# A change to a kernel

A Trainium2 kernel in raw Bass. Each change is traced through the code before it is run; then its result is given, and at the end why.

## The inputs

From the reference program:

~~~python
kernel_name = 'mk_macaron_d2_jaxref_r8_c3f962'
~~~

The reference program's inputs, by name, type and shape:

~~~text
L0_attn_x: float32 [16, 256, 128]
L0_attn_norm1_w: float32 [128]
L0_attn_Wx: float32 [128, 128]
L0_attn_Wy: float32 [128, 128]
L0_attn_conv_w: float32 [4, 128]
L0_attn_conv_b: float32 [128]
L0_attn_Wi: float32 [128, 128]
L0_attn_Wa: float32 [128, 128]
L0_attn_lam: float32 [128]
L0_attn_Wo: float32 [128, 128]
L0_attn_norm2_w: float32 [128]
L0_attn_Wg: float32 [128, 512]
L0_attn_Wu: float32 [128, 512]
L0_attn_Wd: float32 [512, 128]
L0_ffn_weight_q: int8 [128, 128]
L0_ffn_weight_scale: float32 [128]
L0_ffn_bias: float32 [128]
L1_attn_Wq: float32 [128, 128]
L1_attn_bq: float32 [128]
L1_attn_Wk: float32 [128, 128]
L1_attn_bk: float32 [128]
L1_attn_Wv: float32 [128, 128]
L1_attn_bv: float32 [128]
L1_attn_Wg: float32 [128, 128]
L1_attn_bg: float32 [128]
L1_attn_Wo: float32 [128, 128]
L1_attn_bo: float32 [128]
L1_ffn_Wg_s: float32 [256, 128]
L1_ffn_Wu_s: float32 [256, 128]
L1_ffn_Wd_s: float32 [128, 256]
L1_ffn_Wg: float32 [8, 256, 128]
L1_ffn_Wu: float32 [8, 256, 128]
L1_ffn_Wd: float32 [8, 128, 256]
L1_ffn_Wr: float32 [8, 128]
L1_ffn_rb: float32 [8]
~~~

## The kernel

This version passes the check below. Parts that the changes do not touch are left out, as marked.

~~~python
from contextlib import ExitStack
import concourse.bass as bass
from concourse import mybir
ALU = mybir.AluOpType
ACT = mybir.ActivationFunctionType
AX = mybir.AxisListType
# ... lines 7 to 12 stand in the diff
GROUP = 512
TILES = GROUP // P
GROUPS = TOKENS // GROUP
PAIRS = GROUPS // 2
SEQS = GROUP // S
HID = 512
HJ = HID // P
TAPS = 4
# ... lines 21 to 26 stand in the diff
C_CONST = 8.0
N1W, CW0, CB, LAM, N2W, BQ, BK, BG = 0, 1, 5, 6, 7, 8, 9, 10
# ... lines 29 to 44 stand in the diff
        rows = sb("rows", [P, NROWS])
        w_sq = sb("w_sq", [P, 5, P])
        w_gu = sb("w_gu", [P, 2, HID])
        w_dn = sb("w_dn", [P, HJ, P])
        a_sq = sb("a_sq", [P, 5, P])
# ... lines 50 to 59 stand in the diff
        wx_n = sb("wx_n", [P, 2, P])
        wgu_n = sb("wgu_n", [P, 2, HID])
# ... lines 62 to 65 left out
        def two(name, shape, dt=F32):
            return [sb(f"{name}{h}", shape, dt) for h in range(2)]
# ... lines 68 to 75 left out
        xn = two("xn", [P, TILES, P])
        xt = two("xt", [P, GROUP])
# ... lines 78 to 84 left out
        tt = two("tt", [P, TILES, P])
# ... lines 86 to 91 left out
        bufE = two("bufE", [P, GROUP])
        h1 = two("h1", [P, TILES, P])
# ... lines 94 to 99 stand in the diff
        tseg2 = two("tseg2", [P, GROUP // 2])
        probs = two("probs", [P, TILES, E_ROUTED])
# ... lines 102 to 109 stand in the diff
        s_load = sem("s_load")
        s_load2 = sem("s_load2")
        s_act_sp = sem("s_act_sp")
        s_const = sem("s_const")
        s_pool_const = sem("s_pool_const")
        s_act_const = sem("s_act_const")
        s_stats = sem("s_stats")
        s_mom = sem("s_mom"); s_mean = sem("s_mean")
        s_mv = sem("s_mv")
# ... lines 119 to 121 left out
        s_x = sem("s_x")
        s_xtr = sem("s_xtr")
        s_xt = sem("s_xt")
# ... lines 125 to 127 left out
        s_xb = sem("s_xb"); s_xp = sem("s_xp"); s_r2a = sem("s_r2a"); s_r2b = sem("s_r2b"); s_r2 = sem("s_r2")
        s_t = sem("s_t"); s_ttr = sem("s_ttr"); s_tx = sem("s_tx")
        s_conv = sem("s_conv"); s_y = sem("s_y"); s_gates = sem("s_gates"); s_sig = sem("s_sig")
        s_a = sem("s_a"); s_a2 = sem("s_a2"); s_om = sem("s_om"); s_sq = sem("s_sq"); s_ix = sem("s_ix")
        s_b = sem("s_b"); s_scan = sem("s_scan"); s_yb = sem("s_yb"); s_hy = sem("s_hy")
        s_mix = sem("s_mix"); s_h1 = sem("s_h1"); s_ss = sem("s_ss"); s_s2a = sem("s_s2a"); s_s2 = sem("s_s2")
        s_u = sem("s_u"); s_utr = sem("s_utr"); s_ut = sem("s_ut"); s_fg = sem("s_fg"); s_fu = sem("s_fu")
        s_gelu = sem("s_gelu"); s_hid = sem("s_hid"); s_ffn = sem("s_ffn"); s_xh = sem("s_xh")
        s_qkg = sem("s_qkg"); s_v = sem("s_v"); s_qk = sem("s_qk"); s_vb = sem("s_vb")
# ... lines 137 to 149 stand in the diff
            return buf[:, :].rearrange("p (b s) -> p b s", b=SEQS)
        def n(i, h, ph=0):
            return 2 * i + (h + 1 + GROUPS * ph)
# ... lines 153 to 156 left out
        def transposes(pe, ps, src, idn):
            for t in range(TILES):
                m = pe.transpose(ps[:, t * P:(t + 1) * P], src[:, t, :], idn)
# ... lines 160 to 167 stand in the diff
            for h in range(2):
                dve.wait_ge(s_stats, n(i, h, ph))
                dve.tensor_tensor(msum[h][:, :], stats[h][:, :, 1], stats[h][:, :, 4], ALU.add)
                dve.tensor_tensor(mdif[h][:, :], stats[h][:, :, 1], stats[h][:, :, 4], ALU.subtract)
                dve.tensor_tensor(m2[h][:, :], stats[h][:, :, 2], stats[h][:, :, 5], ALU.add).then_inc(s_mom, 1)
            for h in range(2):
                dve.wait_ge(s_mom, n(i, h, ph))
# ... lines 175 to 187 left out
        def ln_gpsimd(pool, i, ph):
            for h in range(2):
                pool.wait_ge(s_mv, n(i, h, ph))
                pool.tensor_tensor(ve[h][:, :], var[h][:, :], ln_eps[:, :], ALU.add).then_inc(s_ve, 1)
                pool.wait_ge(s_ve, n(i, h, ph))
                pool.tensor_tensor(rstd[h][:, :], ve[h][:, :], neg_half[:, :], ALU.pow).then_inc(s_rstd, 1)
# ... lines 194 to 224 stand in the diff
                dve.wait_ge(s_xn, n(i, h, ph))
                dve.tensor_reduce(amax[h][:, :], xn[h][:, :, :], AX.X, ALU.max,
                                  apply_absolute_value=True).then_inc(s_amax, 1)
            for h in range(2):
                dve.wait_ge(s_amax, n(i, h, p))
                dve.tensor_scalar(qs[h][:, :], amax[h][:, :], Q_EPS, 1.0 / 127.0, ALU.max, ALU.mult).then_inc(s_qs, 1)
# ... lines 231 to 325 left out
        def l0_gpsimd(pool, i, ph):
# ... lines 327 to 344 left out
            for h in range(2):
                pool.wait_ge(s_ss, n(i, h))
                pool.tensor_tensor(ss[h][:, :], ss[h][:, :], rms_eps[:, :], ALU.add).then_inc(s_s2a, 1)
                pool.wait_ge(s_s2a, n(i, h))
                pool.tensor_tensor(r2[h][:, :], ss[h][:, :], neg_half[:, :], ALU.pow).then_inc(s_s2, 1)
            for h in range(2):
                pool.wait_ge(s_h1, n(i, h))
                pool.tensor_tensor(xg(i, h), xg(i, h), h1[h][:, :, :], ALU.add).then_inc(s_xh, 1)
# ... lines 353 to 359 stand in the diff
            for h in range(2):
                pe.matmul(pb(h, 2)[:, :], wx_n[:, 1, :], xt[h][:, :], start=True, stop=True).then_inc(s_y, 1)
            for h in range(2):
                pe.wait_ge(s_conv, i * (2 * PAD) + (2 * (PAD - 1) + h + 1))
                pe.matmul(pb(h, 3)[:, :], w_sq[:, 3, :], xc[h][:, :, :], start=True, stop=True)
                pe.matmul(pb(h, 0)[:, :], w_sq[:, 2, :], xc[h][:, :, :], start=True, stop=True).then_inc(s_gates, 1)
            for h in range(2):
                pe.wait_ge(s_hy, n(i, h))
# ... lines 368 to 374 stand in the diff
                    if j >= 2:
                        pe.wait_ge(s_gelu, i * (2 * HJ) + (2 * (j - 2) + h + 1))
# ... lines 377 to 423 left out
        def route_vector(dve, i, p, ph):
# ... lines 425 to 436 left out
            for h in range(2):
                dve.wait_ge(s_cmp, n(i, h, p))
                dve.tensor_tensor(eq[h][:, :, :, :], eq[h][:, :, :, :],
                                  lower[:, None, :, :].to_broadcast([P, TILES, E_ROUTED, E_ROUTED]),
                                  ALU.mult).then_inc(s_cml, 1)
            for h in range(2):
                dve.wait_ge(s_cml, n(i, h, p))
                dve.tensor_tensor(gt[h][:, :, :, :], gt[h][:, :, :, :], eq[h][:, :, :, :], ALU.add).then_inc(s_cms, 1)
            for h in range(2):
                dve.wait_ge(s_cms, n(i, h, p))
# ... lines 447 to 534 stand in the diff
        def gla_vector(dve, i, ph):
            ln_vector(dve, i, ph)
            for h in range(2):
                dve.wait_ge(s_v, n(i, h))
                dve.tensor_tensor(hid[h][:, 0, :].rearrange("p (t d) -> p t d", t=TILES),
                                  pb(h, 0)[:, :].rearrange("p (t d) -> p t d", t=TILES),
                                  rows[:, None, R_BV:R_BV + P].to_broadcast([P, TILES, P]), ALU.add).then_inc(s_vb, 1)
# ... lines 542 to 580 left out
        def gla_gpsimd(pool, i, ph):
            ln_gpsimd(pool, i, ph)
            for h in range(2):
                pool.wait_ge(s_xn, n(i, h, ph))
                pool.tensor_tensor(xg(i, h), xg(i, h), rows[:, None, R_BO:R_BO + P].to_broadcast([P, TILES, P]),
                                   ALU.add).then_inc(s_xbo, 1)
# ... lines 587 to 632 left out
        def gla_scalar(act, i):
            xt_scalar(act, i, 1)
            for h in range(2):
# ... lines 636 to 638 left out
                act.activation(tseg[h][:, :], pb(h, 3)[:, :], ACT.Sigmoid, bias=cols[:, BG:BG + 1]).then_inc(s_qk, 1)
            for h in range(2):
                act.wait_ge(s_cross, n(i, h))
                act.activation(across[h][:, :, :], pb(h, 0)[:, 0:SEQS * P].rearrange("p (b c) -> p b c", b=SEQS),
                               ACT.Copy).then_inc(s_cc, 1)
# ... lines 644 to 659 stand in the diff
            dve.tensor_scalar(wx_n[:, :, :], w_sq[:, 0:2, :], cols[:, N1W:N1W + 1], None, ALU.mult)
            dve.tensor_scalar(wgu_n[:, :, :], w_gu[:, :, :], cols[:, N2W:N2W + 1], None, ALU.mult).then_inc(s_const, 1)
            dve.wait_ge(s_act_const, 1)
            dve.tensor_scalar(sp[:, 3:4], cols[:, LAM:LAM + 1], 0.0, sp[:, 2:3], ALU.max, ALU.add).then_inc(s_const, 1)
            dve.wait_ge(s_const, 2)
# ... lines 665 to 687 stand in the diff
            pool.wait_ge(s_pool_const, 1)
            pool.wait_ge(s_const, 1)
            with pool.Fori(0, PAIRS) as i:
                quant_gpsimd(pool, i, 0, 0)
            with pool.Fori(0, PAIRS) as i:
                l0_gpsimd(pool, i, 1)
            with pool.Fori(0, PAIRS) as i:
# ... lines 695 to 704 stand in the diff
            with pe.Fori(0, PAIRS) as i:
                quant_tensor(pe, i, 0)
            with pe.Fori(0, PAIRS) as i:
                l0_tensor(pe, i)
            with pe.Fori(0, PAIRS) as i:
                quant_tensor(pe, i, 1)
# ... lines 711 to 731 stand in the diff
            act.activation(sp[:, 1:2], sp[:, 0:1], ACT.Exp, scale=-1.0).then_inc(s_act_sp, 1)
            act.wait_ge(s_act_sp, 2)
            act.activation(sp[:, 2:3], sp[:, 1:2], ACT.Ln, bias=1.0).then_inc(s_act_const, 1)
            act.wait_ge(s_const, 3)
            with act.Fori(0, PAIRS) as i:
                quant_scalar(act, i, 0)
            with act.Fori(0, PAIRS) as i:
                l0_scalar(act, i)
            with act.Fori(0, PAIRS) as i:
# ... lines 741 to 754 stand in the diff
    from concourse.bass_utils import run_bass_kernel_spmd as run
    v = {k: np.asarray(a) for k, a in inputs.items()}
    c = np.ascontiguousarray
    def across(*vectors):
# ... lines 759 to 767 stand in the diff
        w = 1 << lv
        col = np.arange(64)[None, :] // w
# ... lines 770 to 776 stand in the diff
        "cols_in": np.stack([v["L0_attn_norm1_w"], *v["L0_attn_conv_w"], v["L0_attn_conv_b"], v["L0_attn_lam"],
                             v["L0_attn_norm2_w"], v["L1_attn_bq"], v["L1_attn_bk"], v["L1_attn_bg"]], axis=1),
# ... lines 779 to 781 left out
        "l0_dn": v["L0_attn_Wd"].reshape(HJ, P, D).transpose(1, 0, 2),
        "l1_sq": np.stack([v["L1_attn_" + k] for k in ("Wq", "Wk", "Wv", "Wg", "Wo")], axis=1),
# ... lines 784 to 798 stand in the diff
    got = r.results[0]["out"]
    return c(got.reshape(P, PAIRS, 2, TILES, D).transpose(1, 2, 3, 0, 4).reshape(B, S, D))
~~~

## The check

Each version is built for the chip and then run in the instruction-level simulator with its race detector on. The run must end, and the outputs must be finite and agree with the reference within bounds. A version can fail by a data race, a semaphore race, a deadlock, NaN or inf, wrong values, a read of memory that it has not written, or a refusal by the build. The simulator fills memory that was never written with NaN and refuses most reads of bytes that still belong to an earlier tile. The race detector takes semaphore waits and drains, with what follows from them, as order. Queue order serves between TensorE's matmuls and transposes, except in the row-tile case below; on another engine it does not order a compute instruction's write after an earlier compute instruction's read, whatever the distance. It also counts as data races, when nothing orders them, two engines on one PSUM bank and 32-partition quadrant, reads included; two matmuls from different row tiles of one tiling mode into one bank and quadrant; and two Pool instructions in which different Q7 cores both read or both write the same 16 partitions, the cores being counted from each operand's start partition. A wait on an engine's compute instruction covers its earlier compute instructions. Most reads of SBUF or PSUM bytes last written under another tensor's name are refused, padding included.

## Change 1, to the kernel above

~~~diff
--- before.py
+++ after.py
@@ -7,6 +7,7 @@
 F32 = mybir.dt.float32
 BF16 = mybir.dt.bfloat16
 I32 = mybir.dt.int32
+U8 = mybir.dt.uint8
 P = 128
 B, S, D = 16, 256, 128
 TOKENS = B * S
@@ -21,6 +22,12 @@
 PAD = TAPS - 1
 E_ROUTED, E_ALL, INNER = 8, 9, 256
 IJ = INNER // P
+SHARED = E_ROUTED
+TOP_K = 2
+NT = TOP_K * TOKENS // P + E_ROUTED
+REGION = TOKENS + P
+BLK = 4
+NB = NT // BLK
 LEVELS = 7
 LN_EPS, RMS_EPS, Q_EPS = 1e-5, 1e-6, 1e-6
 MAGIC = 1.5 * 2.0 ** 23
@@ -29,16 +36,42 @@
 NCOLS = 11
 R_WS, R_QB, R_BV, R_BO, R_RB = 0, P, 2 * P, 3 * P, 4 * P
 NROWS = 4 * P + E_ROUTED
+K_ID, K_BEFORE, K_LOWER, K_REGION, K_PAD, K_J, K_J128 = 0, P, 2 * P, 2 * P + 64, 2 * P + 72, 2 * P + 80, 2 * P + 80 + NT
+NCONST = 2 * P + 80 + 2 * NT
 def macaron_kernel(nc, x_in, wq64, cols_in, rows_in, l0_sq, l0_gu, l0_dn, l1_sq, moe_gu, moe_dn, moe_r,
-                   ident_in, masks_in, lower_in, out):
+                   consts_in, masks_in, rows_by_expert, rows_done, out):
     with ExitStack() as ctx:
         def sb(name, shape, dt=F32):
             return ctx.enter_context(nc.sbuf_tensor(name, shape, dt))
         def sem(name):
             return ctx.enter_context(nc.semaphore(name))
+        ctx.enter_context(nc.allow_low_precision(reason="whole numbers below 2^24"))
         x = sb("x", [P, PAIRS, 2, GROUP])
-        xt_all = sb("xt_all", [P, PAIRS, 2, GROUP])
-        cw = sb("cw", [P, PAIRS, 2, TILES * E_ALL])
+        first2 = sb("first2", [P, PAIRS, 2, TOP_K * TILES * E_ROUTED])
+        place = sb("place", [P, PAIRS, 2, TILES * E_ROUTED])
+        score = sb("score", [P, PAIRS, 2, TOP_K * TILES])
+        gidx = sb("gidx", [P, PAIRS, 2, TOP_K * TILES], I32)
+        carry = [sb(f"carry{h}", [P, E_ROUTED]) for h in range(2)]
+        cnt = sb("cnt", [P, E_ROUTED])
+        tl = sb("tl", [P, 4, E_ROUTED])
+        tiles_e = sb("tiles_e", [P, E_ROUTED])
+        cum = sb("cum", [P, E_ROUTED])
+        start_row = sb("start_row", [P, E_ROUTED])
+        padidx = sb("padidx", [P, E_ROUTED], I32)
+        cmp = sb("cmp", [P, NT, E_ROUTED])
+        cmpt = sb("cmpt", [P, NT, E_ROUTED])
+        etabf = sb("etabf", [P, NT])
+        stab = sb("stab", [P, NT])
+        rtabf = sb("rtabf", [P, NT])
+        etab = sb("etab", [P, NB, BLK], I32)
+        rtab = sb("rtab", [P, NB, BLK], I32)
+        comp = sb("comp", [P, PAIRS * 2, TILES * E_ROUTED])
+        comp2 = sb("comp2", [P, PAIRS * 2, TOP_K, TILES * E_ROUTED])
+        zeros = sb("zeros", [P, P])
+        ones8 = sb("ones8", [P, E_ROUTED])
+        half8 = sb("half8", [P, TOP_K * TILES])
+        ones_bf = sb("ones_bf", [P, P], BF16)
+        before_bf = sb("before_bf", [P, P], BF16)
         wq_int = sb("wq_int", [P, P, 2], I32)
         wq = sb("wq", [P, P], BF16)
         cols = sb("cols", [P, NCOLS])
@@ -50,10 +83,12 @@
         e_gu = sb("e_gu", [P, E_ALL, 2, INNER])
         e_dn = sb("e_dn", [P, E_ALL, IJ, P])
         w_r = sb("w_r", [P, E_ROUTED])
-        ident = sb("ident", [P, P])
+        consts = sb("consts", [P, NCONST])
+        ident = consts[:, K_ID:K_ID + P]
         ident_bf = sb("ident_bf", [P, P], BF16)
-        masks = sb("masks", [P, (LEVELS - 1) * 256 + GROUP], I32)
-        lower = sb("lower", [P, E_ROUTED, E_ROUTED])
+        masks = sb("masks", [P, (LEVELS - 1) * 256 + GROUP], U8)
+        lower = consts[:, K_LOWER:K_LOWER + 64].rearrange("p (e j) -> p e j", e=E_ROUTED)
+        region = consts[:, K_REGION:K_REGION + E_ROUTED]
         neg_half = sb("neg_half", [P, TILES])
         ln_eps = sb("ln_eps", [P, TILES])
         rms_eps = sb("rms_eps", [P, TILES])
@@ -94,6 +129,7 @@
         ss = two("ss", [P, TILES])
         gate = two("gate", [P, HJ, GROUP])
         hid = two("hid", [P, HJ, GROUP])
+        masks_wide = hid[0][:, :, :].rearrange("p j c -> p (j c)").bitcast(I32)
         at = two("at", [P, GROUP])
         across = two("across", [P, SEQS, P])
         tseg = two("tseg", [P, GROUP])
@@ -102,8 +138,20 @@
         gt = two("gt", [P, TILES, E_ROUTED, E_ROUTED])
         eq = two("eq", [P, TILES, E_ROUTED, E_ROUTED])
         rank = two("rank", [P, TILES, E_ROUTED])
-        sg = two("sg", [P, GROUP])
-        eh = [[sb(f"eh{a}{j}", [P, GROUP]) for j in range(IJ)] for a in range(2)]
+        chosen = two("chosen", [P, TILES, E_ROUTED], BF16)
+        slot = two("slot", [P, TILES, E_ROUTED])
+        slotf = two("slotf", [P, TOP_K, TILES, E_ROUTED])
+        scoref = two("scoref", [P, TOP_K, TILES, E_ROUTED])
+        sidx = two("sidx", [P, TOP_K * TILES], I32)
+        gi = two("gi", [P, TOP_K * TILES], I32)
+        sc = two("sc", [P, TOP_K * TILES])
+        got = two("got", [P, TOP_K * TILES, P])
+        tin = [sb(f"tin{k}", [P, P]) for k in range(BLK)]
+        tout = [sb(f"tout{k}", [P, P]) for k in range(BLK)]
+        tint = two("tint", [P, P])
+        tsil = two("tsil", [P, INNER])
+        thid = two("thid", [P, INNER])
+        thidt = two("thidt", [P, IJ, P])
         bank = [ctx.enter_context(nc.psum_tensor(f"bank{i}", [P, GROUP], F32)) for i in range(8)]
         def pb(h, k):
             return bank[4 * h + k]
@@ -137,13 +185,26 @@
         s_q0 = sem("s_q0"); s_lvl = sem("s_lvl"); s_upd = sem("s_upd")
         s_pred = sem("s_pred"); s_cross = sem("s_cross"); s_cc = sem("s_cc"); s_o = sem("s_o")
         s_oc = sem("s_oc"); s_op = sem("s_op"); s_xbo = sem("s_xbo"); s_dg = sem("s_dg")
-        s_xta = sem("s_xta"); s_rl = sem("s_rl"); s_rlb = sem("s_rlb"); s_pr = sem("s_pr"); s_cmp = sem("s_cmp")
-        s_cml = sem("s_cml"); s_cms = sem("s_cms"); s_rank = sem("s_rank"); s_rk2 = sem("s_rk2")
-        s_cw = sem("s_cw")
-        s_eg = sem("s_eg"); s_eu = sem("s_eu")
-        s_silu = sem("s_silu"); s_eh = sem("s_eh"); s_ed = sem("s_ed"); s_acc = sem("s_acc")
+        s_rl = sem("s_rl"); s_rlb = sem("s_rlb"); s_pr = sem("s_pr"); s_cmp = sem("s_cmp")
+        s_cml = sem("s_cml"); s_cms = sem("s_cms"); s_rank = sem("s_rank"); s_first2 = sem("s_first2")
+        s_pref = sem("s_pref"); s_slot = sem("s_slot"); s_prod = sem("s_prod"); s_idx = sem("s_idx")
+        s_place = sem("s_place")
+        s_scat = [sem(f"s_scat{h}") for h in range(2)]
+        s_tab = sem("s_tab")
+        s_zero = sem("s_zero"); s_zfill = sem("s_zfill"); s_pad = sem("s_pad")
+        s_sg = sem("s_sg"); s_su = sem("s_su"); s_silu = sem("s_silu"); s_sh = sem("s_sh"); s_sd = sem("s_sd")
+        s_xsh = sem("s_xsh")
+        s_gi = sem("s_gi"); s_sc = sem("s_sc"); s_add0 = sem("s_add0")
+        s_got = [sem(f"s_got{h}") for h in range(2)]
+        s_in = [sem(f"s_in{k}") for k in range(BLK)]
+        s_st = [sem(f"s_st{k}") for k in range(BLK)]
+        s_tt = sem("s_tt"); s_ttc = sem("s_ttc"); s_tgu = sem("s_tgu"); s_tsil = sem("s_tsil")
+        s_thid = sem("s_thid"); s_tht = sem("s_tht"); s_thc = sem("s_thc"); s_tdn = sem("s_tdn")
+        s_tyc = sem("s_tyc")
         s_out = sem("s_out")
-        LOADS = 14
+        LOADS = 13
+        rows_done_flat = rows_done
+        rows_done = rows_done.rearrange("(b k p) d -> p b k d", b=NB, k=BLK)
         def xg(i, h):
             return x[:, i, h, :].rearrange("p (t d) -> p t d", t=TILES)
         def seqs(buf):
@@ -160,8 +221,6 @@
             return m
         def ln_vector(dve, i, ph):
             for h in range(2):
-                if ph:
-                    dve.wait_ge(s_x, n(i, h, ph - 1))
                 for t in range(TILES):
                     m = dve.bn_stats(stats[h][:, t, :], xg(i, h)[:, t, :])
                 m.then_inc(s_stats, 1)
@@ -194,31 +253,12 @@
         def xt_tensor(pe, i, ph, k):
             for h in range(2):
                 pe.wait_ge(s_xn, n(i, h, ph))
-                transposes(pe, pb(h, 0), xn[h], ident[:, :]).then_inc(s_xtr, 1)
+                transposes(pe, pb(h, 0), xn[h], ident).then_inc(s_xtr, 1)
         def xt_scalar(act, i, k):
             for h in range(2):
                 act.wait_ge(s_xtr, n(i, h, k))
                 act.activation(xt[h][:, :], pb(h, 0)[:, :], ACT.Copy).then_inc(s_xt, 1)
         block = ctx.enter_context(nc.Block())
-        @block.sync
-        def _(sp_):
-            for g in range(PAIRS):
-                sp_.dma_start(x[:, g, :, :], x_in[:, g, :, :]).then_inc(s_load, 16)
-            for dst, src in ((cols, cols_in), (rows, rows_in), (ident, ident_in),
-                             (masks, masks_in)):
-                sp_.dma_start(dst[:, :], src).then_inc(s_load, 16)
-            sp_.dma_start(wq_int[:, :, :], wq64.bitcast(I32).rearrange("p (n w) -> p n w", w=2)).then_inc(s_load, 16)
-            sp_.dma_start(lower[:, :, :], lower_in).then_inc(s_load, 16)
-            sp_.dma_start(w_sq[:, :, :], l0_sq).then_inc(s_load, 16)
-            sp_.dma_start(w_gu[:, :, :], l0_gu).then_inc(s_load, 16)
-            sp_.dma_start(w_dn[:, :, :], l0_dn).then_inc(s_load, 16)
-            sp_.dma_start(w_r[:, :], moe_r).then_inc(s_load, 16)
-            sp_.dma_start(a_sq[:, :, :], l1_sq).then_inc(s_load2, 16)
-            sp_.dma_start(e_gu[:, :, :, :], moe_gu).then_inc(s_load2, 16)
-            sp_.dma_start(e_dn[:, :, :, :], moe_dn).then_inc(s_load2, 16)
-            sp_.wait_ge(s_x, GROUPS * 6)
-            sp_.dma_start(out, x[:, :, :, :]).then_inc(s_out, 16)
-            sp_.wait_ge(s_out, 16)
         def quant_vector(dve, i, p, ph):
             ln_vector(dve, i, ph)
             for h in range(2):
@@ -353,7 +393,7 @@
         def l0_tensor(pe, i):
             for h in range(2):
                 pe.wait_ge(s_t, n(i, h))
-                transposes(pe, pb(h, 0), tt[h], ident[:, :]).then_inc(s_ttr, 1)
+                transposes(pe, pb(h, 0), tt[h], ident).then_inc(s_ttr, 1)
             for h in range(2):
                 pe.wait_ge(s_tx, n(i, h))
                 pe.matmul(pb(h, 1)[:, :], wx_n[:, 0, :], xt[h][:, :], start=True, stop=True).then_inc(s_xb, 1)
@@ -368,7 +408,7 @@
                 tile_mm(pe, pb(h, 1), bufE[h], w_sq[:, 4, :]).then_inc(s_mix, 1)
             for h in range(2):
                 pe.wait_ge(s_u, n(i, h))
-                transposes(pe, pb(h, 3), tt[h], ident[:, :]).then_inc(s_utr, 1)
+                transposes(pe, pb(h, 3), tt[h], ident).then_inc(s_utr, 1)
             for j in range(HJ):
                 for h in range(2):
                     pe.wait_ge(s_ut, n(i, h))
@@ -447,88 +487,272 @@
                 dve.tensor_reduce(rank[h][:, :, :], gt[h][:, :, :, :], AX.X, ALU.add).then_inc(s_rank, 1)
             for h in range(2):
                 dve.wait_ge(s_rank, n(i, h, p))
-                dve.tensor_scalar(rank[h][:, :, :], rank[h][:, :, :], 2.0, 0.5, ALU.is_lt, ALU.mult).then_inc(s_rk2, 1)
-            for h in range(2):
-                dve.wait_ge(s_rk2, n(i, h, p))
-                cwg = cw[:, i, h, :].rearrange("p (t e) -> p t e", t=TILES)
-                dve.tensor_tensor(cwg[:, :, 1:], rank[h][:, :, :], probs[h][:, :, :], ALU.mult).then_inc(s_cw, 1)
+                f2 = first2[:, i, h, :].rearrange("p (r t e) -> p r t e", r=TOP_K, t=TILES)
+                for r in range(TOP_K):
+                    dve.tensor_scalar(f2[:, r, :, :], rank[h][:, :, :], float(r), None, ALU.is_equal)
+                dve.tensor_scalar(chosen[h][:, :, :], rank[h][:, :, :], float(TOP_K), None, ALU.is_lt).then_inc(s_first2, 1)
+            for h in range(2):
+                dve.wait_ge(s_pref, n(i, h, p))
+                dve.wait_ge(s_slot, 2 * i + (h + 1 + (GROUPS + 1) * p))
+                pref = pb(h, 1)[:, 0:(TILES + 1) * E_ROUTED].rearrange("p (t e) -> p t e", e=E_ROUTED)
+                dve.tensor_tensor(slot[h][:, :, :], pref[:, 0:TILES, :],
+                                  carry[h][:, None, :].to_broadcast([P, TILES, E_ROUTED]), ALU.add)
+                dve.tensor_tensor(carry[1 - h][:, :], carry[h][:, :], pref[:, TILES, :], ALU.add).then_inc(s_slot, 1)
+            for h in range(2):
+                dve.wait_ge(s_slot, 2 * i + (h + 2 + (GROUPS + 1) * p))
+                f2 = first2[:, i, h, :].rearrange("p (r t e) -> p r t e", r=TOP_K, t=TILES)
+                bc = [P, TOP_K, TILES, E_ROUTED]
+                dve.tensor_tensor(slotf[h][:, :, :, :], f2, slot[h][:, None, :, :].to_broadcast(bc), ALU.mult)
+                dve.tensor_tensor(scoref[h][:, :, :, :], f2, probs[h][:, None, :, :].to_broadcast(bc),
+                                  ALU.mult).then_inc(s_prod, 1)
+            for h in range(2):
+                dve.wait_ge(s_prod, n(i, h, p))
+                dve.tensor_reduce(sidx[h][:, :], slotf[h][:, :, :, :].rearrange("p r t e -> p (r t) e"), AX.X, ALU.add)
+                dve.tensor_reduce(score[:, i, h, :], scoref[h][:, :, :, :].rearrange("p r t e -> p (r t) e"),
+                                  AX.X, ALU.add).then_inc(s_idx, 1)
+            for j in range(IJ):
+                for h in range(2):
+                    dve.wait_ge(s_silu, 2 * IJ * i + (2 * j + h + 1 + GROUPS * IJ * p))
+                    dve.wait_ge(s_su, 2 * IJ * i + (2 * j + h + 1 + GROUPS * IJ * p))
+                    dve.tensor_tensor(hid[h][:, j, :], gate[h][:, j, :], pb(h, 3)[:, :], ALU.mult).then_inc(s_sh, 1)
+            for h in range(2):
+                dve.wait_ge(s_sd, n(i, h, p))
+                dve.scalar_tensor_tensor(out=x[:, i, h, :], in0=pb(h, 0)[:, :], scalar=0.5, in1=x[:, i, h, :],
+                                         op0=ALU.mult, op1=ALU.add).then_inc(s_xsh, 1)
+            for h in range(2):
+                dve.wait_ge(s_scat[h], 16 * TOP_K * TILES * (i + (1 + PAIRS * p)))
         def route_gpsimd(pool, i, p, ph):
             ln_gpsimd(pool, i, ph)
             for h in range(2):
-                pool.wait_ge(s_xt, n(i, h, [0, 2][p]))
-                pool.tensor_copy(xt_all[:, i, h, :], xt[h][:, :]).then_inc(s_xta, 1)
+                pool.wait_ge(s_idx, n(i, h, p))
+                pool.tensor_tensor(place[:, i, h, :].rearrange("p (t e) -> p t e", t=TILES), slot[h][:, :, :],
+                                   region[:, None, :].to_broadcast([P, TILES, E_ROUTED]), ALU.subtract).then_inc(s_place, 1)
+                for r in range(TOP_K):
+                    for t in range(TILES):
+                        k = r * TILES + t
+                        pool.indirect_dma_start(out=rows_by_expert, out_offset=bass.IndirectOffsetOnAxis(
+                            ap=sidx[h][:, k:k + 1], axis=0), in_=xn[h][:, t, :], in_offset=None).then_inc(s_scat[h], 16)
         def route_tensor(pe, i, p, ph):
             xt_tensor(pe, i, ph, [0, 2][p])
             for h in range(2):
                 pe.wait_ge(s_xt, n(i, h, [0, 2][p]))
                 tile_mm(pe, pb(h, 1), xt[h], w_r[:, :], E_ROUTED).then_inc(s_rl, 1)
+            def shared_up(j, h):
+                if j:
+                    pe.wait_ge(s_sh, 2 * IJ * i + (2 * (j - 1) + h + 1 + GROUPS * IJ * p))
+                pe.matmul(pb(h, 2)[:, :], e_gu[:, SHARED, 0, j * P:(j + 1) * P], xt[h][:, :],
+                          start=True, stop=True).then_inc(s_sg, 1)
+                pe.matmul(pb(h, 3)[:, :], e_gu[:, SHARED, 1, j * P:(j + 1) * P], xt[h][:, :],
+                          start=True, stop=True).then_inc(s_su, 1)
+            shared_up(0, 0)
+            shared_up(0, 1)
+            for h in range(2):
+                pe.wait_ge(s_first2, n(i, h, p))
+                for t in range(TILES + 1):
+                    dst = pb(h, 1)[:, t * E_ROUTED:(t + 1) * E_ROUTED]
+                    for u in range(t):
+                        m = pe.matmul(dst, ones_bf[:, :], chosen[h][:, u, :], start=(u == 0), stop=(u == t - 1 and t == TILES))
+                    if t < TILES:
+                        pe.matmul(dst, before_bf[:, :], chosen[h][:, t, :], start=(t == 0), stop=True)
+                m.then_inc(s_pref, 1)
+            for j in range(1, IJ):
+                for h in range(2):
+                    shared_up(j, h)
+            for h in range(2):
+                pe.wait_ge(s_sh, 2 * IJ * i + (2 * (IJ - 1) + h + 1 + GROUPS * IJ * p))
+                for t in range(TILES):
+                    for j in range(IJ):
+                        m = pe.matmul(pb(h, 0)[:, t * P:(t + 1) * P], hid[h][:, j, t * P:(t + 1) * P],
+                                      e_dn[:, SHARED, j, :], start=(j == 0), stop=(j == IJ - 1))
+                m.then_inc(s_sd, 1)
         def route_scalar(act, i, p):
             xt_scalar(act, i, [0, 2][p])
             for h in range(2):
                 act.wait_ge(s_rlb, n(i, h, p))
                 act.activation(probs[h][:, :, :], probs[h][:, :, :], ACT.Sigmoid).then_inc(s_pr, 1)
-        STEPS = 2 * E_ALL
-        G_BANK, U_BANK, Y_BANK = (0, 1), (2, 3), (4, 5)
-        def unit(i, p, st, j):
-            return i * (STEPS * IJ) + (st * IJ + j + p * PAIRS * STEPS * IJ)
-        def step_no(i, p, st):
-            return i * STEPS + (st + p * PAIRS * STEPS)
-        def moe_tensor(pe, i, p):
-            def up(st):
-                h, e = divmod(st, E_ALL)
+            for j in range(IJ):
+                for h in range(2):
+                    act.wait_ge(s_sg, 2 * IJ * i + (2 * j + h + 1 + GROUPS * IJ * p))
+                    act.activation(gate[h][:, j, :], pb(h, 2)[:, :], ACT.Silu).then_inc(s_silu, 1)
+        TAB = 10
+        def tables_vector(dve, p):
+            k = [TAB * p]
+            def done(ins):
+                k[0] += 1
+                ins.then_inc(s_tab, 1)
+                dve.wait_ge(s_tab, k[0])
+            def over_e(a, w):
+                return a[:, None, :].to_broadcast([P, w, E_ROUTED])
+            dve.wait_ge(s_slot, (GROUPS + 1) * (p + 1))
+            done(dve.tensor_tensor(cnt[:, :], carry[0][:, :], region, ALU.subtract))
+            dve.tensor_tensor(padidx[:, :], cnt[:, :], consts[:, K_PAD:K_PAD + E_ROUTED], ALU.add)
+            done(dve.tensor_scalar(tl[:, 0, :], cnt[:, :], 1.0 / P, (P / 2 - 0.5) / P, ALU.mult, ALU.add))
+            done(dve.tensor_scalar(tl[:, 1, :], tl[:, 0, :], MAGIC, None, ALU.add))
+            done(dve.tensor_scalar(tiles_e[:, :], tl[:, 1, :], -MAGIC, None, ALU.add))
+            done(dve.tensor_tensor_scan(cum[:, :], ones8[:, :], tiles_e[:, :], 0.0, ALU.mult, ALU.add))
+            dve.tensor_tensor(tl[:, 2, :], cum[:, :], tiles_e[:, :], ALU.subtract)
+            done(dve.tensor_tensor(cmp[:, :, :], consts[:, K_J:K_J + NT, None].to_broadcast([P, NT, E_ROUTED]),
+                                   over_e(cum, NT), ALU.is_ge))
+            dve.tensor_scalar(start_row[:, :], tl[:, 2, :], float(P), None, ALU.mult)
+            dve.tensor_tensor(cmpt[:, :, :], cmp[:, :, :], over_e(tiles_e, NT), ALU.mult)
+            dve.tensor_reduce(etab[:, :, :].rearrange("p a b -> p (a b)"), cmp[:, :, :], AX.X, ALU.add)
+            done(dve.tensor_reduce(etabf[:, :], cmp[:, :, :], AX.X, ALU.add))
+            dve.tensor_reduce(stab[:, :], cmpt[:, :, :], AX.X, ALU.add)
+            dve.wait_ge(s_place, GROUPS * (p + 1))
+            dve.tensor_tensor(comp[:, :, :].rearrange("p g (t e) -> p (g t) e", e=E_ROUTED),
+                              place[:, :, :, :].rearrange("p a h (t e) -> p (a h t) e", e=E_ROUTED),
+                              over_e(start_row, PAIRS * 2 * TILES), ALU.add)
+            done(dve.scalar_tensor_tensor(out=rtabf[:, :], in0=etabf[:, :], scalar=float(REGION),
+                                          in1=consts[:, K_J128:K_J128 + NT], op0=ALU.mult, op1=ALU.add))
+            dve.scalar_tensor_tensor(out=rtab[:, :, :].rearrange("p a b -> p (a b)"), in0=stab[:, :], scalar=-float(P),
+                                     in1=rtabf[:, :], op0=ALU.mult, op1=ALU.add)
+            done(dve.tensor_tensor(comp2[:, :, :, :],
+                                   first2[:, :, :, :].rearrange("p a h (r c) -> p (a h) r c", r=TOP_K),
+                                   comp[:, :, None, :].to_broadcast([P, PAIRS * 2, TOP_K, TILES * E_ROUTED]), ALU.mult))
+            done(dve.tensor_reduce(gidx[:, :, :, :].rearrange("p a h k -> p (a h k)"),
+                                   comp2[:, :, :, :].rearrange("p g r (t e) -> p (g r t) e", e=E_ROUTED), AX.X, ALU.add))
+        def pad_gpsimd(pool, p):
+            pool.wait_ge(s_tab, TAB * p + 2)
+            for e in range(E_ROUTED):
+                pool.indirect_dma_start(out=rows_by_expert, out_offset=bass.IndirectOffsetOnAxis(
+                    ap=padidx[:, e:e + 1], axis=0), in_=zeros[:, 0:P], in_offset=None).then_inc(s_pad, 16)
+        def lag(i, k, d):
+            b, kk = (i, k - d) if k >= d else (i - 1, k - d + BLK)
+            if isinstance(i, int) and not 0 <= b < NB:
+                return None
+            return b, kk
+        def cnt_at(b, k, p, back=0):
+            if isinstance(b, int):
+                v = BLK * b + k + 1 - back + NT * p
+                return v if v > 0 else None
+            return b * BLK + (k + 1 - back + NT * p)
+        def wait_tiles(eng, s, v):
+            if v is not None:
+                eng.wait_ge(s, v)
+        def over_blocks(eng, block_of):
+            block_of(0)
+            with eng.Fori(1, NB) as i:
+                block_of(i)
+            block_of(NB)
+        def experts_sync(sp_, p):
+            sp_.wait_ge(s_scat[0], 16 * TOP_K * TILES * PAIRS * (p + 1))
+            sp_.wait_ge(s_scat[1], 16 * TOP_K * TILES * PAIRS * (p + 1))
+            sp_.wait_ge(s_pad, 16 * E_ROUTED * (p + 1))
+            sp_.wait_ge(s_tab, TAB * (p + 1))
+            def block_of(i):
+                for k in range(BLK):
+                    if isinstance(i, int) and i >= NB:
+                        continue
+                    row = sp_.value_load(rtab[0:1, i, k:k + 1], min_val=0, max_val=E_ROUTED * REGION + (E_ROUTED - 1) * P)
+                    v = cnt_at(i, k, p, BLK)
+                    wait_tiles(sp_, s_tt, v)
+                    sp_.dma_start(tin[k][:, :], rows_by_expert[bass.ds(row, P), :]).then_inc(s_in[k], 16)
+            over_blocks(sp_, block_of)
+        def experts_tensor(pe, p):
+            def transpose_in(b, k):
+                pe.wait_ge(s_in[k], b * 16 + 16 * (1 + NB * p))
+                wait_tiles(pe, s_ttc, cnt_at(b, k, p, 2))
+                pe.transpose(bank[2 + k % 2][:, 0:P], tin[k][:, :], ident).then_inc(s_tt, 1)
+            def up(b, k):
+                e = pe.value_load(etab[0:1, b, k:k + 1], min_val=0, max_val=E_ROUTED)
+                wait_tiles(pe, s_ttc, cnt_at(b, k, p))
+                wait_tiles(pe, s_thid, cnt_at(b, k, p, 2))
+                pe.matmul(bank[k % 2][:, :], tint[k % 2][:, :],
+                          e_gu[:, e, :, :].rearrange("p a n -> p (a n)"), start=True, stop=True).then_inc(s_tgu, 1)
+            def transpose_hidden(b, k):
+                wait_tiles(pe, s_thid, cnt_at(b, k, p))
+                wait_tiles(pe, s_thc, cnt_at(b, k, p, 2))
                 for j in range(IJ):
-                    pe.wait_ge(s_silu, unit(i, p, st, j) + 1)
-                    pe.matmul(bank[G_BANK[j]][:, :], e_gu[:, e, 0, j * P:(j + 1) * P], xt_all[:, i, h, :],
-                              start=True, stop=True).then_inc(s_eg, 1)
-                    pe.wait_ge(s_eh, unit(i, p, st, j) + 1)
-                    pe.matmul(bank[U_BANK[j]][:, :], e_gu[:, e, 1, j * P:(j + 1) * P], xt_all[:, i, h, :],
-                              start=True, stop=True).then_inc(s_eu, 1)
-            def down(st):
-                e = st % E_ALL
-                pe.wait_ge(s_eh, unit(i, p, st, IJ - 1) + 3)
-                pe.wait_ge(s_acc, step_no(i, p, st) + 1)
-                y = bank[Y_BANK[st % 2]]
-                for t in range(TILES):
-                    for j in range(IJ):
-                        m = pe.matmul(y[:, t * P:(t + 1) * P], eh[st % 2][j][:, t * P:(t + 1) * P], e_dn[:, e, j, :],
-                                      start=(j == 0), stop=(j == IJ - 1))
-                m.then_inc(s_ed, 1)
-            up(0)
-            for st in range(1, STEPS):
-                up(st)
-                down(st - 1)
-            down(STEPS - 1)
-        def moe_scalar(act, i, p):
-            for st in range(STEPS):
+                    m = pe.transpose(bank[4 + k % 2][:, j * P:(j + 1) * P], thid[k % 2][:, j * P:(j + 1) * P], ident)
+                m.then_inc(s_tht, 1)
+            def down(b, k):
+                e = pe.value_load(etab[0:1, b, k:k + 1], min_val=0, max_val=E_ROUTED)
+                wait_tiles(pe, s_thc, cnt_at(b, k, p))
+                wait_tiles(pe, s_tyc, cnt_at(b, k, p, 2))
                 for j in range(IJ):
-                    act.wait_ge(s_eg, unit(i, p, st, j) + 1)
-                    act.wait_ge(s_eh, unit(i, p, st, j) + 1)
-                    act.activation(sg[j][:, :], bank[G_BANK[j]][:, :], ACT.Silu).then_inc(s_silu, 1)
-        def moe_vector(dve, i, p):
-            def hidden(st):
-                for j in range(IJ):
-                    dve.wait_ge(s_silu, unit(i, p, st, j) + 3)
-                    dve.wait_ge(s_eu, unit(i, p, st, j) + 1)
-                    if st >= 2:
-                        dve.wait_ge(s_ed, step_no(i, p, st - 2) + 1)
-                    dve.tensor_tensor(eh[st % 2][j][:, :], sg[j][:, :], bank[U_BANK[j]][:, :], ALU.mult).then_inc(s_eh, 1)
-            def add(st):
-                h, e = divmod(st, E_ALL)
-                dve.wait_ge(s_ed, step_no(i, p, st) + 1)
-                dve.wait_ge(s_acc, step_no(i, p, st) + 2)
-                for t in range(TILES):
-                    m = dve.scalar_tensor_tensor(out=xg(i, h)[:, t, :], in0=bank[Y_BANK[st % 2]][:, t * P:(t + 1) * P],
-                                                 scalar=cw[:, i, h, t * E_ALL + e:t * E_ALL + e + 1],
-                                                 in1=xg(i, h)[:, t, :], op0=ALU.mult, op1=ALU.add)
-                m.then_inc(s_acc, 1)
-                if e == E_ALL - 1:
-                    dve.wait_ge(s_acc, step_no(i, p, st) + 3)
-                    dve.sem_inc(s_x, 1)
-            hidden(0)
-            for st in range(1, STEPS):
-                hidden(st)
-                add(st - 1)
-            add(STEPS - 1)
+                    m = pe.matmul(bank[6 + k % 2][:, 0:P], thidt[k % 2][:, j, :], e_dn[:, e, j, :],
+                                  start=(j == 0), stop=(j == IJ - 1))
+                m.then_inc(s_tdn, 1)
+            pe.wait_ge(s_tab, TAB * (p + 1))
+            pe.wait_ge(s_xsh, GROUPS * (p + 1))
+            def block_of(i):
+                for k in range(BLK):
+                    for d, stage in enumerate((transpose_in, up, transpose_hidden, down)):
+                        at_ = lag(i, k, d)
+                        if at_:
+                            stage(*at_)
+            over_blocks(pe, block_of)
+        def experts_scalar(act, p):
+            def silu(b, k):
+                wait_tiles(act, s_tgu, cnt_at(b, k, p))
+                wait_tiles(act, s_thid, cnt_at(b, k, p, 2))
+                act.activation(tsil[k % 2][:, :], bank[k % 2][:, 0:INNER], ACT.Silu).then_inc(s_tsil, 1)
+            def copy_hidden(b, k):
+                wait_tiles(act, s_tht, cnt_at(b, k, p))
+                wait_tiles(act, s_tdn, cnt_at(b, k, p, 2))
+                act.activation(thidt[k % 2][:, :, :], bank[4 + k % 2][:, 0:INNER].rearrange("p (j c) -> p j c", j=IJ),
+                               ACT.Copy).then_inc(s_thc, 1)
+            def store(b, k):
+                wait_tiles(act, s_tyc, cnt_at(b, k, p))
+                act.dma_start(rows_done[:, b, k, :], tout[k][:, :]).then_inc(s_st[k], 16)
+            def block_of(i):
+                for k in range(BLK):
+                    for d, stage in ((1, silu), (2, copy_hidden), (4, store)):
+                        at_ = lag(i, k, d)
+                        if at_:
+                            stage(*at_)
+            over_blocks(act, block_of)
+        def experts_vector(dve, p):
+            def copy_in(b, k):
+                wait_tiles(dve, s_tt, cnt_at(b, k, p))
+                wait_tiles(dve, s_tgu, cnt_at(b, k, p, 2))
+                dve.tensor_copy(tint[k % 2][:, :], bank[2 + k % 2][:, 0:P]).then_inc(s_ttc, 1)
+            def hidden(b, k):
+                wait_tiles(dve, s_tsil, cnt_at(b, k, p))
+                wait_tiles(dve, s_tht, cnt_at(b, k, p, 2))
+                dve.tensor_tensor(thid[k % 2][:, :], tsil[k % 2][:, :], bank[k % 2][:, INNER:2 * INNER],
+                                  ALU.mult).then_inc(s_thid, 1)
+            def copy_out(b, k):
+                wait_tiles(dve, s_tdn, cnt_at(b, k, p))
+                if not (isinstance(b, int) and b == 0 and p == 0):
+                    dve.wait_ge(s_st[k], b * 16 + 16 * NB * p)
+                dve.tensor_copy(tout[k][:, :], bank[6 + k % 2][:, 0:P]).then_inc(s_tyc, 1)
+            def block_of(i):
+                for k in range(BLK):
+                    for d, stage in ((0, copy_in), (1, hidden), (3, copy_out)):
+                        at_ = lag(i, k, d)
+                        if at_:
+                            stage(*at_)
+            over_blocks(dve, block_of)
+        def fetch_vector(dve, i, p, after=None):
+            for h in range(2):
+                if after is not None:
+                    dve.wait_ge(s_x, n(after, h, 3))
+                dve.tensor_copy(gi[h][:, :], gidx[:, i, h, :]).then_inc(s_gi, 1)
+        def fetch_gpsimd(pool, i, p):
+            for h in range(2):
+                pool.wait_ge(s_gi, n(i, h, p))
+                pool.tensor_tensor(sc[h][:, :], score[:, i, h, :], half8[:, :], ALU.mult).then_inc(s_sc, 1)
+                for k in range(TOP_K * TILES):
+                    pool.indirect_dma_start(out=got[h][:, k, :], out_offset=None, in_=rows_done_flat,
+                                            in_offset=bass.IndirectOffsetOnAxis(ap=gi[h][:, k:k + 1], axis=0)
+                                            ).then_inc(s_got[h], 16)
+        def stored(pool, p):
+            for k in range(BLK):
+                pool.wait_ge(s_st[k], 16 * NB * (p + 1))
+        def combine_vector(dve, i, p):
+            for r in range(TOP_K):
+                for h in range(2):
+                    if r == 0:
+                        dve.wait_ge(s_sc, n(i, h, p))
+                        dve.wait_ge(s_got[h], 16 * TOP_K * TILES * (i + (1 + PAIRS * p)))
+                    else:
+                        dve.wait_ge(s_add0, n(i, h, p))
+                    for t in range(TILES):
+                        k = r * TILES + t
+                        m = dve.scalar_tensor_tensor(out=xg(i, h)[:, t, :], in0=got[h][:, k, :], scalar=sc[h][:, k:k + 1],
+                                                     in1=xg(i, h)[:, t, :], op0=ALU.mult, op1=ALU.add)
+                    m.then_inc(s_x if r else s_add0, 1)
         COPIES = LEVELS + 1
         def halves(buf, w):
             return buf[:, :].rearrange("p (b two r) -> p b two r", two=2, r=w)
@@ -644,16 +868,41 @@
             for h in range(2):
                 act.wait_ge(s_o, n(i, h))
                 act.activation(bufE[h][:, :], pb(h, 1)[:, :], ACT.Copy).then_inc(s_oc, 1)
+        @block.sync
+        def _(sp_):
+            for g in range(PAIRS):
+                sp_.dma_start(x[:, g, :, :], x_in[:, g, :, :]).then_inc(s_load, 16)
+            for dst, src in ((cols, cols_in), (rows, rows_in), (consts, consts_in)):
+                sp_.dma_start(dst[:, :], src).then_inc(s_load, 16)
+            sp_.dma_start(wq_int[:, :, :], wq64.bitcast(I32).rearrange("p (n w) -> p n w", w=2)).then_inc(s_load, 16)
+            sp_.dma_start(masks_wide, masks_in).then_inc(s_load, 16)
+            sp_.dma_start(w_sq[:, :, :], l0_sq).then_inc(s_load, 16)
+            sp_.dma_start(w_gu[:, :, :], l0_gu).then_inc(s_load, 16)
+            sp_.dma_start(w_dn[:, :, :], l0_dn).then_inc(s_load, 16)
+            sp_.dma_start(w_r[:, :], moe_r).then_inc(s_load, 16)
+            sp_.dma_start(a_sq[:, :, :], l1_sq).then_inc(s_load2, 16)
+            sp_.dma_start(e_gu[:, :, :, :], moe_gu).then_inc(s_load2, 16)
+            sp_.dma_start(e_dn[:, :, :, :], moe_dn).then_inc(s_load2, 16)
+            sp_.wait_ge(s_zero, 1)
+            for e in range(E_ROUTED):
+                first = E_ROUTED * REGION + e * P
+                sp_.dma_start(rows_by_expert[first:first + P, :], zeros[:, :]).then_inc(s_zfill, 16)
+            sp_.wait_ge(s_zfill, 16 * E_ROUTED)
+            experts_sync(sp_, 0)
+            experts_sync(sp_, 1)
+            sp_.wait_ge(s_x, GROUPS * 6)
+            sp_.dma_start(out, x[:, :, :, :]).then_inc(s_out, 16)
+            sp_.wait_ge(s_out, 16)
         @block.vector
         def _(dve):
-            dve.sem_inc(s_eh, 2)
-            dve.sem_inc(s_acc, 2)
             for h in range(2):
                 dve.memset(at[h][:, :], 0.0)
                 dve.memset(xp[h][:, :, 0:PAD], 0.0)
             dve.wait_ge(s_load, 16 * LOADS)
             dve.tensor_copy(wq[:, :], wq_int[:, :, 0])
-            dve.tensor_copy(ident_bf[:, :], ident[:, :])
+            dve.tensor_copy(ident_bf[:, :], ident)
+            dve.tensor_copy(masks[:, :], masks_wide)
+            dve.tensor_copy(before_bf[:, :], consts[:, K_BEFORE:K_BEFORE + P])
             for t in range(TILES):
                 dve.tensor_scalar(half_ws[:, t, :], rows[:, R_WS:R_WS + P], 0.5, None, ALU.mult)
                 dve.tensor_scalar(half_qb[:, t, :], rows[:, R_QB:R_QB + P], 0.5, None, ALU.mult)
@@ -665,23 +914,45 @@
             dve.tensor_scalar(decay[:, :], sp[:, 3:4], -C_CONST, None, ALU.mult).then_inc(s_const, 1)
             with dve.Fori(0, PAIRS) as i:
                 quant_vector(dve, i, 0, 0)
+            dve.wait_ge(s_x, GROUPS)
             with dve.Fori(0, PAIRS) as i:
                 l0_vector(dve, i, 1)
+            dve.wait_ge(s_x, 2 * GROUPS)
             with dve.Fori(0, PAIRS) as i:
                 quant_vector(dve, i, 1, 2)
+            dve.wait_ge(s_x, 3 * GROUPS)
+            dve.tensor_copy(carry[0][:, :], region).then_inc(s_slot, 1)
             with dve.Fori(0, PAIRS) as i:
                 route_vector(dve, i, 0, 3)
-            with dve.Fori(0, PAIRS) as i:
-                moe_vector(dve, i, 0)
-            with dve.Fori(0, PAIRS) as i:
+            tables_vector(dve, 0)
+            experts_vector(dve, 0)
+            fetch_vector(dve, 0, 0)
+            def recurrence(i, more):
+                combine_vector(dve, i, 0)
+                if more:
+                    fetch_vector(dve, i + 1, 0, after=i)
+                else:
+                    dve.wait_ge(s_x, n(i, 1, 3))
                 gla_vector(dve, i, 4)
+            with dve.Fori(0, PAIRS - 1) as i:
+                recurrence(i, True)
+            recurrence(PAIRS - 1, False)
+            dve.wait_ge(s_tab, TAB)
+            dve.wait_ge(s_x, 5 * GROUPS)
+            dve.tensor_copy(carry[0][:, :], region).then_inc(s_slot, 1)
             with dve.Fori(0, PAIRS) as i:
                 route_vector(dve, i, 1, 5)
+            tables_vector(dve, 1)
+            experts_vector(dve, 1)
             with dve.Fori(0, PAIRS) as i:
-                moe_vector(dve, i, 1)
+                fetch_vector(dve, i, 1)
+                combine_vector(dve, i, 1)
         @block.gpsimd
         def _(pool):
-            pool.memset(cw[:, :, :, :], 0.5)
+            pool.memset(zeros[:, :], 0.0).then_inc(s_zero, 1)
+            pool.memset(ones8[:, :], 1.0)
+            pool.memset(half8[:, :], 0.5)
+            pool.memset(ones_bf[:, :], 1.0)
             pool.memset(ln_eps[:, :], LN_EPS)
             pool.memset(rms_eps[:, :], RMS_EPS)
             pool.memset(neg_half[:, :], -0.5).then_inc(s_pool_const, 1)
@@ -695,10 +966,19 @@
                 quant_gpsimd(pool, i, 1, 2)
             with pool.Fori(0, PAIRS) as i:
                 route_gpsimd(pool, i, 0, 3)
-            with pool.Fori(0, PAIRS) as i:
+            pad_gpsimd(pool, 0)
+            stored(pool, 0)
+            fetch_gpsimd(pool, 0, 0)
+            with pool.Fori(0, PAIRS - 1) as i:
+                fetch_gpsimd(pool, i + 1, 0)
                 gla_gpsimd(pool, i, 4)
+            gla_gpsimd(pool, PAIRS - 1, 4)
             with pool.Fori(0, PAIRS) as i:
                 route_gpsimd(pool, i, 1, 5)
+            pad_gpsimd(pool, 1)
+            stored(pool, 1)
+            with pool.Fori(0, PAIRS) as i:
+                fetch_gpsimd(pool, i, 1)
         @block.tensor
         def _(pe):
             pe.wait_ge(s_const, 1)
@@ -711,21 +991,14 @@
             pe.wait_ge(s_load2, 48)
             with pe.Fori(0, PAIRS) as i:
                 route_tensor(pe, i, 0, 3)
-            pe.wait_ge(s_cw, GROUPS)
-            pe.wait_ge(s_xta, GROUPS)
-            with pe.Fori(0, PAIRS) as i:
-                moe_tensor(pe, i, 0)
+            experts_tensor(pe, 0)
             with pe.Fori(0, PAIRS) as i:
                 gla_tensor(pe, i, 4)
             with pe.Fori(0, PAIRS) as i:
                 route_tensor(pe, i, 1, 5)
-            pe.wait_ge(s_cw, 2 * GROUPS)
-            pe.wait_ge(s_xta, 2 * GROUPS)
-            with pe.Fori(0, PAIRS) as i:
-                moe_tensor(pe, i, 1)
+            experts_tensor(pe, 1)
         @block.scalar
         def _(act):
-            act.sem_inc(s_silu, 2)
             act.wait_ge(s_load, 16 * LOADS)
             act.activation(sp[:, 0:1], cols[:, LAM:LAM + 1], ACT.Abs).then_inc(s_act_sp, 1)
             act.wait_ge(s_act_sp, 1)
@@ -741,14 +1014,12 @@
                 quant_scalar(act, i, 1)
             with act.Fori(0, PAIRS) as i:
                 route_scalar(act, i, 0)
-            with act.Fori(0, PAIRS) as i:
-                moe_scalar(act, i, 0)
+            experts_scalar(act, 0)
             with act.Fori(0, PAIRS) as i:
                 gla_scalar(act, i)
             with act.Fori(0, PAIRS) as i:
                 route_scalar(act, i, 1)
-            with act.Fori(0, PAIRS) as i:
-                moe_scalar(act, i, 1)
+            experts_scalar(act, 1)
 def kernel(**inputs):
     import numpy as np
     import concourse.bacc as bacc
@@ -759,9 +1030,9 @@
         return c(np.broadcast_to(np.concatenate(vectors)[None, :], (P, sum(len(a) for a in vectors))))
     def tokens(a):
         return a.reshape(PAIRS, 2, TILES, P, D).transpose(3, 0, 1, 2, 4).reshape(P, PAIRS, 2, GROUP)
-    gate_up = np.stack([np.concatenate([v["L1_ffn_Wg_s"][None], v["L1_ffn_Wg"]]),
-                        np.concatenate([v["L1_ffn_Wu_s"][None], v["L1_ffn_Wu"]])], axis=1)
-    down = np.concatenate([v["L1_ffn_Wd_s"][None], v["L1_ffn_Wd"]])
+    gate_up = np.stack([np.concatenate([v["L1_ffn_Wg"], v["L1_ffn_Wg_s"][None]]),
+                        np.concatenate([v["L1_ffn_Wu"], v["L1_ffn_Wu_s"][None]])], axis=1)
+    down = np.concatenate([v["L1_ffn_Wd"], v["L1_ffn_Wd_s"][None]])
     row = np.arange(P)[:, None]
     levels = []
     for lv in range(LEVELS - 1):
@@ -770,7 +1041,12 @@
         levels.append(np.tile((row // w == 2 * col), (1, TILES)))
     levels.append(np.tile(row == np.arange(P)[None, :], (1, TILES)))
     masks = np.concatenate(levels, axis=1).astype(np.int32)
-    lower = np.tile((np.arange(E_ROUTED)[None, :] < np.arange(E_ROUTED)[:, None])[None], (P, 1, 1)).astype(np.float32)
+    ee = np.arange(E_ROUTED)
+    region = np.tile(ee * REGION, (P, 1))
+    consts = np.concatenate([np.eye(P), row < np.arange(P)[None, :],
+                             np.tile((ee[None, :] < ee[:, None]).reshape(1, -1), (P, 1)),
+                             region, region + row, np.tile(np.arange(NT), (P, 1)),
+                             np.tile(np.arange(NT) * P, (P, 1))], axis=1).astype(np.float32)
     arrays = {
         "x_in": tokens(v["L0_attn_x"].reshape(TOKENS, D)),
         "wq64": v["L0_ffn_weight_q"].T.astype(np.int64),
@@ -784,15 +1060,16 @@
         "moe_gu": gate_up.transpose(3, 0, 1, 2),
         "moe_dn": down.transpose(2, 0, 1).reshape(IJ, P, E_ALL, D).transpose(1, 2, 0, 3),
         "moe_r": v["L1_ffn_Wr"].T,
-        "ident_in": np.eye(P, dtype=np.float32),
+        "consts_in": consts,
         "masks_in": masks,
-        "lower_in": lower,
     }
     nc = bacc.Bacc("TRN2", target_bir_lowering=False, num_devices=1)
     args, feed = [], {}
     for name, a in arrays.items():
         feed[name] = c(a)
         args.append(nc.dram_tensor(name, a.shape, mybir.dt.from_np(a.dtype), kind="ExternalInput").ap())
+    args.append(nc.dram_tensor("rows_by_expert", ((E_ROUTED + 1) * REGION, D), F32, kind="Internal").ap())
+    args.append(nc.dram_tensor("rows_done", (NT * P, D), F32, kind="Internal").ap())
     args.append(nc.dram_tensor("out", (P, PAIRS, 2, GROUP), F32, kind="ExternalOutput").ap())
     macaron_kernel(nc, *args)
     r = run(nc, [feed], core_ids=[0])
~~~

### Trace

1. The diff, in order.
   - Constants: U8, SHARED, TOP_K=2, NT=72, REGION=4224, BLK=4, NB=18, K_* offsets.
   - Signature: two DRAM scratch arguments, `rows_by_expert` and `rows_done`. Buffers: `xt_all`, `cw`, `sg`, `eh`, `ident`, `lower` go; tables, `got`, `tin`, `tout` and others come. `masks` becomes U8, staged in `hid[0]`.
   - Semaphores: new routing, table and expert sets; LOADS is 13.
   - `ln_vector`: the `s_x` wait goes.
   - Routing: prefix sums in `pb(h,1)`, shared expert in `pb(h,0)`, `pb(h,2)`, `pb(h,3)`, scatters.
   - Tables, pads, a four-tile expert pipeline over banks 0-7, fetch and combine.
   - Streams: phase waits on `s_x`; combine, fetch and GLA share one DVE loop, `recurrence`.
   - Host: expert order, `consts`, two internal DRAM tensors.

2. Sizes and loads. GROUPS=8, PAIRS=4. Loads on `s_load`: 4 for x, 3 for cols/rows/consts, then wq_int, masks, w_sq, w_gu, w_dn, w_r, which is 13. Removed bytes per partition: 16384+1152+8192+4096+512+8192+256 = 38784. Added: about 39168. Growth is near 0.4 KiB, and the full total cannot be formed from the printed lines. `masks_wide` has 2048 words, exactly `hid[0]`, and the DVE copy out of it precedes a `s_const` increment that DVE itself waits for.

3. Are the table rows always written memory? `tiles_e` rounds cnt/128+0.496: 0 gives 0, 1 gives 1, 128 gives 1. Each region gets 128 zero rows from cnt onward, so the last partial tile is covered. The number of used tiles is at least 64. Tile 71 then reads row 8*REGION + 7*128 at most, and the sync queue zero-fills exactly eight blocks there. `etab` is 8 for those, the shared expert, a legal index. No unwritten row is reached.

4. Prefix counts. For t=0 the `before_bf` matmul has start=True; for t=4 four `ones_bf` matmuls run with start at u=0. The groups in `pb(h,1)` are sequential, and the Trainium skill's PSUM page says a start clears bits, not data, so finished columns survive. `s_slot`: the initial copy gives 1, h=0 waits 1 and makes 2, h=1 waits 2. Phase 0 ends at 9, the second copy makes 10, and p=1 first waits 0+0+1+9=10. Counts agree.

5. Can a reused routing buffer be overwritten early? `sidx[h]` and `xn[h]` are held until the closing `s_scat` waits, 128 per pair and h. `slot[h]` is read by Pool for `place`; before the next slot write DVE needs the next normalised rows, which depend on Pool's later LN result. `hid` waits through `s_sd`. These accesses are ordered.

6. Expert pipeline, k=2. `transpose_in` writes bank 2 after `s_ttc` for k=0. `up` writes bank 0 after `s_thid` for k=0; silu reads that bank, and hidden reads it only after `s_tsil`. Bank 4 is freed by `s_thc`, bank 6 by `s_tyc`. `tout[k]` waits `s_st[k]` >= 16b+288p. At i=0, `lag` drops the negative blocks; at i=18, only lagged stages remain. No missing edge or cycle appears, and entry waits for `s_xsh` >= 8.

7. Pool gathers. `got[h]` is refilled only after `s_gi` from a DVE copy queued after the old combine, and that completion covers the combine's reads. `sc[h]` is covered likewise. `stored` waits all 18 stores per k.

8. Which values does `s_x` take in `recurrence`? Phases 0 to 2 leave it at 24. Each phase owes eight increments: the old LN at ph=5 waited n(i,h,4), up to 40, before the last MoE phase could run, and the final wait is `GROUPS * 6` = 48. Hence GLA adds two per pair, though its incrementing line is left out. Combine adds two per pair through `m.then_inc(s_x if r else s_add0, 1)`.

9. Pair 0: combine brings 25 and 26. `dve.wait_ge(s_x, n(after, h, 3))` waits 25 and 26, which are those very increments. GLA 0 then brings 27 and 28, and these must exist before the kernel's later waits can pass. If DVE makes them, they sit before pair 1's combine on the same queue.

10. Pair 1: combine's last writes will bring 29 and 30. The waits are n(1,0,3)=2+1+24=27 and n(1,1,3)=28. Both values are supplied by GLA 0, so neither wait reaches pair 1's combine. Pair 2 waits 29 and 30 while its combine brings 33 and 34. The last pair waits n(3,1,3)=32, while its combine brings 37 and 38. From pair 1 on, the threshold is behind.

11. Does anything else order that combine before its reader? After it come two `tensor_copy(gi...)` without a wait on DVE's own result, then `gla_vector` enters `ln_vector`. Its former wait is removed, so `dve.bn_stats(stats[h][:, t, :], xg(i, h)[:, t, :])` reads x at once. `s_add0` covers only the r=0 writes; the r=1 writes to the same x remain uncovered. The Trainium skill's VectorE page says the DRAIN does not make a same-engine read after write safe, and asks for a semaphore. An intervening op avoided staleness in its measurements, but the check counts waits and drains as order. The values would probably still be right in the simulator.

12. Other phase boundaries: waits 8, 16, 24 and 40 each equal the full total of finished phases, so those removed LN waits are replaced. The interleaved phase alone mixes two phases' increments.

13. Weighing. The first expected failure is the unordered pair of combine's x write and GLA's statistics read at pair 1, present on every schedule. A semaphore race would need GLA's increments to come from another engine, which the unprinted line leaves possible but less likely. Some room stays for the detector accepting same-queue read-after-write. The forecast is a data race.

Verdict before the run: it fails with a data race (chance of passing: 27 in 100).

### Result

The version failed with a data race.

~~~text
RaceCondition: Single-core race (core 0)
READ(x) without proper synchronization with prior op WRITE(x) which is DVE instruction #1366, but this READ is only synchronized with DVE instructions through #1365.
Prior Instruction I-1370 : DVE TensorScalarPtr wait:S[s_add0]>=R[DVE_tmp_1301] out=[dt.float32@x_set:R[DVE_tmp_1313][[4096, 128], [1, 128]]] in=[dt.float32@got0_set+512:[[1024, 128], [1, 128]], dt.float32@sc0_set+4:[[8, 128], [1, 1]], dt.float32@x_set:R[DVE_tmp_1313][[4096, 128], [1, 128]]] op0=AluOpType.mult reverse0=False op1=AluOpType.add reverse1=False apply_transpose=False is_tensor_scalar_addr=False is_scalar_tensor_tensor=True is_tensor_tensor_scan=False negate_second_output=False 
Current Instruction I-1399 : DVE BNStats out=[dt.float32@stats0_set:[[24, 128], [1, 6]]] in=[dt.float32@x_set:R[DVE_tmp_1313][[4096, 128], [1, 128]]] 
~~~

## Trying a fix

Steps 8 to 11 of the trace found this fault: the write named #1366 is combine's first `r=1` write, at `got0_set+512`, beyond the #1365 covered by `s_add0`. Waits of 27 and 28 pass on GLA 0's likely increments, so `n(after, h, 3)` and `n(i, 1, 3)` must count four per pair.

~~~diff
--- before.py
+++ after.py
@@ -728,5 +728,5 @@
             for h in range(2):
                 if after is not None:
-                    dve.wait_ge(s_x, n(after, h, 3))
+                    dve.wait_ge(s_x, 4 * after + (3 * GROUPS + h + 1))
                 dve.tensor_copy(gi[h][:, :], gidx[:, i, h, :]).then_inc(s_gi, 1)
         def fetch_gpsimd(pool, i, p):
@@ -933,5 +933,5 @@
                     fetch_vector(dve, i + 1, 0, after=i)
                 else:
-                    dve.wait_ge(s_x, n(i, 1, 3))
+                    dve.wait_ge(s_x, 4 * i + (3 * GROUPS + 2))
                 gla_vector(dve, i, 4)
             with dve.Fori(0, PAIRS - 1) as i:
~~~

The waits become 25/26, 29/30, 33/34 and 38, exactly the values that each pair's own combine brings, so its `r=1` writes are covered before `bn_stats`. Nothing waits for a later increment, provided GLA adds its two per pair on DVE, which is likely but left out. Totals of 40 and 48 stay. The main risk is a second fault hidden in later GLA pairs or in phase 1's table, scatter or gather reuse. Chance of passing: 77 in 100.

The patched version passed the check.

The run confirms that waits counting four `s_x` increments per pair order combine's last additions before the reads, and that no second fault stops the check; the patched version was not run on a chip. It cures the fault for the check and gives up no part of the change. The two hunks were tested only together. That GLA adds its two on DVE was a guess at left-out lines, marked likely, and both thresholds lean on that count.

## Why change 1 failed

The deciding rule is the check's: a DVE read of what DVE wrote needs a wait or a drain that covers the write. Before the change `ln_vector` waited on `s_x` for the finished phase before it, with no other phase's increments between. On a chip, the VectorE page says that the DRAIN does not make this safe, but that one intervening DVE op removed the measured staleness; here several intervene.

On a chip. Only the checker objects to this; by the code and the pages no harm to the result on a chip follows (not run).

The trace in hindsight. The forecast was right. Step 10 decided it by counting pair 1's waits against its increments; step 11 followed this to `bn_stats` and named `s_add0` as covering only r=0. Steps 8 to 10 rested on left-out GLA lines for two `s_x` increments per pair; the patched version bears out at least that many, since pair 1's wait for 30 would otherwise never be met. Step 13's doubts are settled: the detector did not accept queue order for this read, and it reported a data race first.

To carry over. When a change interleaves two phases that increment one semaphore, recount each wait on it for every loop trip: a threshold computed for one phase alone can be met by the other phase's increments.
